# A change to a kernel

A Trainium2 kernel in Tile. Each change is traced through the code before it is run; then its result is given, and at the end why.

## The inputs

The reference program's inputs, by name, type and shape:

~~~text
L0_attn_a_x: float32 [8, 256, 128]
L0_attn_a_w_q: float32 [128, 64]
L0_attn_a_w_k: float32 [128, 64]
L0_attn_a_w_v1: float32 [128, 64]
L0_attn_a_w_v2: float32 [64, 128]
L0_attn_b_W_theta: float32 [32, 128]
L0_attn_b_W_phi: float32 [32, 128]
L0_attn_b_W_g: float32 [128, 128]
L0_ffn_router_w: float32 [8, 128]
L0_ffn_router_b: float32 [8]
L0_ffn_w1: float32 [8, 128, 512]
L0_ffn_b1: float32 [8, 512]
L0_ffn_w2: float32 [8, 512, 128]
L0_ffn_b2: float32 [8, 128]
L0_ffn_gamma: float32 [128]
L0_ffn_beta: float32 [128]
L1_attn_a_q_w: float32 [128, 128]
L1_attn_a_q_b: float32 [128]
L1_attn_a_k_w: float32 [128, 128]
L1_attn_a_k_b: float32 [128]
L1_attn_a_v_w: float32 [128, 256]
L1_attn_a_v_b: float32 [256]
L1_attn_a_g_w: float32 [128, 256]
L1_attn_a_g_b: float32 [256]
L1_attn_a_o_w: float32 [256, 128]
L1_attn_a_o_b: float32 [128]
L1_attn_b_Wq: float32 [128, 128]
L1_attn_b_Aq: float32 [128, 8]
L1_attn_b_Bq: float32 [8, 128]
L1_attn_b_Wk: float32 [128, 128]
L1_attn_b_Ak: float32 [128, 8]
L1_attn_b_Bk: float32 [8, 128]
L1_attn_b_Wv: float32 [128, 128]
L1_attn_b_Av: float32 [128, 8]
L1_attn_b_Bv: float32 [8, 128]
L1_attn_b_Wo: float32 [128, 128]
L1_attn_b_bo: float32 [128]
L1_ffn_w_gate: int32 [384, 128]
L1_ffn_w_up: int32 [384, 128]
L1_ffn_w_down: int32 [128, 384]
~~~

## The kernel

This version passes the check below. Parts that the changes do not touch are left out, as marked.

~~~python
from collections import deque
from contextlib import ExitStack
import numpy as np
import concourse.bass as bass
import concourse.tile as tile
from concourse import mybir
from concourse.masks import make_identity
from concourse._compat import with_exitstack
F32 = mybir.dt.float32
I32 = mybir.dt.int32
AF = mybir.ActivationFunctionType
ALU = mybir.AluOpType
AX = mybir.AxisListType
P = 128
B, S, D = 8, 256, 128
GROUPS = 4
NT = 4
N = NT * P
HEADS = 16
KDIM = 8
VDIM = 16
VONE = VDIM + 1
ONES = VDIM
HV = HEADS * VONE
WORK = 576
EPS = 1e-5
MASKED = -1e30
PE, ACT, DVE, POOL, SP = "pe", "act", "dve", "pool", "sp"
HANDOFF = {PE: 0.3, ACT: 0.2, DVE: 0.2, POOL: 0.25, SP: 2.3}
TABLE_LOAD = 1.3
class Thread:
    def __init__(self, steps, rank, t, last):
        self.steps, self.rank, self.t, self.last = steps, rank, t, last
        self.done, self.joiners = False, []
    def after(self, engine=None):
        return self.t + (HANDOFF[self.last] if self.last not in (None, engine) else 0.0)
class Store:
    def __init__(self, items, strict):
        self.items = [(0.0, n, item) for n, item in enumerate(items)]
        self.waiting, self.strict = [], strict
    def next(self):
        times = sorted(i[0] for i in self.items)
        best = None
        asked = sorted((w for w in self.waiting), key=lambda w: (w[0].rank, w[1]))
        for w in asked:
            if len(times) >= w[2]:
# ... lines 47 to 55 left out
class Plan:
    def __init__(self):
        self.free = {e: 0.0 for e in (PE, ACT, DVE, POOL, SP)}
        self.steps = {e: [] for e in self.free}
        self.stores, self.untils, self.sleeping = [], [], []
        self.table = None
        self.current = None
        self.count = 0
        self.now = 0.0
    def store(self, items, strict=False):
        s = Store(items, strict)
        self.stores.append(s)
        return s
    def spawn(self, steps, rank=None):
        c = self.current
        th = Thread(steps, c.rank if rank is None else rank, c.t if c else 0.0, c.last if c else None)
        self.resume(th, None)
        return th
    def start(self, steps, rank, us):
        def later():
            yield wake(us)
            yield from steps
        self.spawn(later(), rank)
    def put(self, store, *items):
        for item in items:
            self.count += 1
            store.items.append((self.current.after(), self.count, item))
    def resume(self, th, value):
        outer, self.current = self.current, th
# ... lines 85 to 92 left out
        self.current = outer
# ... lines 94 to 98 left out
        elif kind == "get":
            want[1].waiting.append((th, self.count, want[2]))
        elif kind == "join":
            th.join = want[1]
# ... lines 103 to 109 left out
    def joined(self, th):
        if th.join and all(j.done for j in th.join):
            th.t, th.last = max([th.after()] + [j.after() for j in th.join]), None
            th.join = None
            th.ready_to_go = True
            self.go.append(th)
    def run(self):
        self.go = []
        while True:
# ... lines 119 to 121 left out
            if fired:
# ... lines 123 to 125 left out
                self.resume(u[0], None)
                continue
            best = None
            if self.sleeping:
                best = (min(self.sleeping)[0], None, None)
            for e, queue in self.steps.items():
                if queue:
                    start = max(self.free[e], min(q[0] for q in queue))
                    if best is None or start < best[0]:
                        best = (start, e, None)
            for s in self.stores:
                found = s.next()
                if found and (best is None or found[0] < best[0]):
                    best = (found[0], None, s)
            if best is None:
                break
            start, e, s = best
            self.now = max(self.now, start)
            if e is None and s is None:
                nap = min(self.sleeping)
                self.sleeping.remove(nap)
                nap[2].t, nap[2].last = max(nap[2].t, start), None
                self.resume(nap[2], None)
                continue
            if s is not None:
                s.items.sort(key=lambda i: i[:2])
                w = s.next()[1]
                s.waiting.remove(w)
                got = [s.items.pop(0)[2] for _ in range(w[2])]
                w[0].t, w[0].last = start, None
                self.resume(w[0], got[0] if w[2] == 1 else got)
                continue
            able = [q for q in self.steps[e] if q[0] <= start]
            q = min(able, key=lambda q: (q[4] not in (None, self.table), q[1].rank, q[2]))
            _, th, _, us, table = q
            for queue in self.steps.values():
                queue[:] = [r for r in queue if r[1] is not th]
            if table not in (None, self.table):
                us += TABLE_LOAD
                self.table = table
# ... lines 166 to 168 left out
        stuck = [s.waiting for s in self.stores if s.waiting] + self.untils
        assert not stuck, f"the plan is stuck at {self.now}: {stuck}"
def step(engine, us, table=None):
    return ("step", ((engine, us, table),))
def either(*choices):
    return ("step", tuple((e, us, None) for e, us in choices))
def get(store, n=1):
    return ("get", store, n)
def join(threads):
    return ("join", list(threads))
def until(condition):
    return ("until", condition)
def wake(us):
    return ("at", us)
@with_exitstack
def hybrid(ctx: ExitStack, tc: tile.TileContext, t: dict, out: bass.AP):
    nc = tc.nc
    plan = Plan()
    put, spawn = plan.put, plan.spawn
    const = ctx.enter_context(tc.tile_pool(name="const", bufs=1))
    psum = ctx.enter_context(tc.tile_pool(name="psum", bufs=1, space=bass.MemoryType.PSUM))
    def buffer(name, shape, dtype=F32):
        return const.tile(shape, dtype, tag=name, name=name)
    def buffers(name, n, shape):
        return plan.store([buffer(f"{name}{i}", shape) for i in range(n)])
    def load(name, shape, src=None, dtype=F32):
        tl = buffer(f"c_{name}", shape, dtype)
        nc.sync.dma_start(tl, t[name] if src is None else src)
        plan.free[SP] += 0.5
        return tl
    def load_row(name, n):
        tl = buffer(f"c_{name}", [P, n])
        nc.scalar.dma_start(tl, t[name].partition_broadcast(P))
        return tl
# ... lines 203 to 205 left out
    for g in range(GROUPS):
        x.append(buffer(f"x{g}", [P, NT, D]))
    nc.sync.dma_start(x[0], x_in[0])
    a_t = load("a_t", [64, 3, P])
# ... lines 210 to 218 left out
    w_ret_vg = load("r_vg", [P, 512])
    own_head = load("r_own", [P, HEADS, VONE])
    w_ret_o = load("r_o", [P, 2, D], t["r_o"].rearrange("(c p) d -> p c d", p=P))
    wi_gate = load("g_gate", [P, 384], dtype=I32)
# ... lines 223 to 234 left out
    nc.scalar.dma_start(b_ret_qk, t["r_qkb"])
    b_ret_vg = load_row("r_vgb", 512)
    b_ret_o = load_row("r_ob", D)
    b_lora_o = load_row("l_ob", D)
    ident = buffer("ident", [P, P])
    make_identity(nc, ident)
    minus_half = buffer("mhalf", [P, NT])
    nc.gpsimd.memset(minus_half, -0.5)
    causal_add = buffer("causal_add", [P, 3, P])
    nc.gpsimd.memset(causal_add, 0.0)
    for c in (0, 2):
        nc.gpsimd.affine_select(
            out=causal_add[:, c, :], in_=causal_add[:, c, :], compare_op=ALU.is_ge,
            fill=MASKED, base=0, pattern=[[-1, P]], channel_multiplier=1,
        )
    causal_add = causal_add.rearrange("p a b -> p (a b)")
    plan.free[POOL], plan.free[ACT] = 4.5, 8.0
    banks = [psum.tile([P, N], F32, tag=f"bank{i}", name=f"bank{i}") for i in range(4)]
    twins = [psum.tile([P, 2, N], F32, tag=f"twin{i}", name=f"twin{i}") for i in range(2)]
    of_twins = [tw[:, k, :] for tw in twins for k in range(2)]
    bank = plan.store(banks + of_twins, strict=True)
    first_twin, second_twin = plan.store([]), plan.store([])
    work = buffers("work", 31, [P, WORK])
    small = buffers("small", 16, [P, P])
    probs = buffers("probs", 6, [P, 2, N])
    wide = buffers("wide", 4, [P, 2, N])
    r_spread = buffers("r_spread", 2, [P, 4, 2, S])
    l_spread = buffers("l_spread", 2, [P, 4, 2, S])
    r_values = buffers("r_values", 3, [P, 2, HV + KDIM * 2])
    l_values = buffers("l_values", 3, [P, 2, HV + KDIM * 2])
    chunk_mul = buffer("chunk_mul", [P, 64])
    made = {}
    def view(buf, pattern, n=N, **sizes):
        return buf[:, :n].rearrange(pattern, **sizes)
    def flat(tl):
        return tl.rearrange("p a b -> p (a b)")
    def tokens(row, n):
        return row.unsqueeze(1).to_broadcast([P, n, row.shape[1]])
    def spread_over(a, n):
        return a.unsqueeze(2).to_broadcast([P, a.shape[1], n])
    def copied(dst, src, us):
        e = yield either((ACT, us), (DVE, us + 0.1))
        (nc.scalar.copy if e == ACT else nc.vector.tensor_copy)(dst, src)
    def constants():
        yield step(POOL, 1.2)
        for e in range(2):
            half = slice(64 * e, 64 * e + 64)
            nc.gpsimd.memset(chunk_mul[half, :], 1.0)
            nc.gpsimd.affine_select(
                out=chunk_mul[half, :], in_=chunk_mul[half, :], compare_op=ALU.is_ge,
                fill=0.0, base=0, pattern=[[1, 64]], channel_multiplier=-1,
            )
        for store in (r_values, r_spread, l_values, l_spread):
            for _, _, tl in list(store.items):
                if tl.shape[1] == 2:
                    yield step(POOL, 0.6)
                    nc.gpsimd.memset(tl, 1.0)
                else:
                    for c in range(2):
                        yield step(POOL, 0.95)
                        nc.gpsimd.memset(tl[:, :, c, :], float(c))
        made["constants"] = True
    def causal_weights():
        w = buffer("a_w", [P, 2, P])
        ps = yield get(bank)
        yield step(PE, 0.5)
        nc.tensor.matmul(ps[:, :P], a_t[:, 0, :], a_t[:, 1, :], start=True, stop=True)
        nc.tensor.matmul(ps[:, P : 2 * P], a_t[:, 2, :], a_v2, start=True, stop=True)
        yield step(DVE, 0.6)
        nc.vector.tensor_scalar_mul(w[:, 0, :], ps[:, :P], 0.125)
        nc.vector.tensor_copy(w[:, 1, :], ps[:, P : 2 * P])
        put(bank, ps)
        made["causal"] = w
    def linear_weights():
        w = buffer("b_w", [P, P])
        ps = yield get(bank)
        yield step(PE, 0.3)
        nc.tensor.matmul(ps[:, :P], b_tp[:, 1, :], b_tp[:, 0, :], start=True, stop=True)
        yield step(DVE, 0.3)
        nc.vector.tensor_scalar_mul(w, ps[:, :P], float(D**-0.5))
        put(bank, ps)
        made["linear"] = w
    def retention_weights():
        for w in (w_ret_vg, b_ret_vg):
            yield step(DVE, 0.9)
            v = w[:, : HEADS * VDIM].rearrange("p (h d) -> p h d", h=HEADS)
            mean = buffer("r_mean", [P, HEADS]) if w is w_ret_vg else buffer("r_mean_b", [P, HEADS])
            nc.vector.tensor_reduce(mean, v, AX.X, ALU.add)
            nc.vector.scalar_tensor_tensor(
                v, spread_over(mean, VDIM), -1.0 / VDIM, v, ALU.mult, ALU.add
            )
        made["retention"] = True
    def silu_weights():
        ws = []
        for wi in (wi_gate, wi_up, wi_down):
            w = wi.bitcast(F32)
            yield step(DVE, 0.75)
            nc.vector.tensor_copy(w, wi)
            nc.vector.tensor_scalar_mul(w, w, float(np.float32(1.0 / 127.0)))
            ws.append(w)
        made["silu"] = ws
    def softmax_weights():
        w = w_lora
        ps = yield get(bank)
# ... lines 339 to 351 left out
    def layernorm(src, y):
        s = yield get(small)
        stats = view(s, "p (t c) -> p t c", 24, t=NT)
        mv = s[:, 24:32].rearrange("p (t c) -> p t c", t=NT)
# ... lines 356 to 364 left out
        nc.gpsimd.tensor_tensor(shift, shift, rstd, ALU.mult)
        def half(tiles):
            for i in tiles:
                e = yield either((ACT, 0.32), (DVE, 0.4))
                if e == ACT:
# ... lines 370 to 372 left out
                    )
                else:
                    nc.vector.tensor_scalar(
                        y[:, i, :], src[:, i, :], mv[:, i, 0:1], rstd[:, i : i + 1],
                        ALU.subtract, ALU.mult,
                    )
        yield join([spawn(half(range(2 * k, 2 * k + 2))) for k in range(2)])
        put(small, s)
    def transposed(y):
        yT = yield get(work)
        ps = yield get(bank)
        yield step(PE, 0.46)
        for i in range(NT):
            nc.tensor.transpose(ps[:, i * P : (i + 1) * P], y[:, i, :], ident)
        yield from copied(yT[:, :N], ps, 0.6)
        put(bank, ps)
        return yT
    def normalised(g, keep=False):
        y = yield get(work)
        y4 = view(y, "p (t d) -> p t d", t=NT)
        yield from layernorm(x[g], y4)
        yT = yield from transposed(y4)
        if keep:
            return y, y4, yT
        put(work, y)
        return yT
    def add_row_to(g, row):
        yield step(POOL, 1.27)
        nc.gpsimd.tensor_tensor(x[g], x[g], tokens(row, NT), ALU.add)
    def add_to(g, tiles, ps):
        xs = flat(x[g][:, tiles, :])
        yield step(DVE, 0.16 + 0.135 * (tiles.stop - tiles.start))
        nc.vector.tensor_tensor(xs, ps, xs, ALU.add)
    def by_tiles(ps, w, yT, tiles=range(NT)):
        for n, i in enumerate(tiles):
            nc.tensor.matmul(
                ps[:, n * D : (n + 1) * D], yT[:, i * P : (i + 1) * P], w, start=True, stop=True
            )
# ... lines 411 to 414 left out
        def queries():
            ps = yield get(bank)
            yield step(PE, 0.86)
            nc.tensor.matmul(ps, w[:, 0, :], yT[:, :N], start=True, stop=True)
            yield from copied(q[:, :N], ps, 0.6)
            put(bank, ps)
        def value():
            ps = yield get(bank)
            yield step(PE, 0.86)
            by_tiles(ps, w[:, 1, :], yT)
            yield from copied(values[:, :N], ps, 0.6)
            put(bank, ps)
        def sequence(b):
            at = b * S
            v = view(values, "p (t d) -> p t d", t=NT)
            blocks = ((0, 0, P), (P, P, 3 * P))
            p = yield get(work)
            pT = yield get(work)
            s = yield get(small)
            nmax, sums = s[:, 0:2], s[:, 2:4]
            ps = yield get(bank)
            yield step(PE, 0.65)
            for q0, lo, hi in blocks:
                nc.tensor.matmul(
                    ps[:, lo:hi], q[:, at + q0 : at + q0 + P], yT[:, at : at + hi - lo],
                    start=True, stop=True,
                )
            yield step(DVE, 0.56)
            nc.vector.tensor_tensor(p[:, : 3 * P], ps[:, : 3 * P], causal_add, ALU.add)
            put(bank, ps)
            yield step(DVE, 0.69)
            for i, (q0, lo, hi) in enumerate(blocks):
                nc.vector.tensor_reduce(nmax[:, i : i + 1], p[:, lo:hi], AX.X, ALU.max, negate=True)
            yield step(ACT, 1.3, "exp")
            for i, (q0, lo, hi) in enumerate(blocks):
                nc.scalar.activation(
                    p[:, lo:hi], p[:, lo:hi], AF.Exp, bias=nmax[:, i : i + 1],
                    accum_out=sums[:, i : i + 1],
                )
            ps = yield get(bank)
            yield step(PE, 0.34)
            for i in range(3):
                nc.tensor.transpose(ps[:, i * P : (i + 1) * P], p[:, i * P : (i + 1) * P], ident)
            yield from copied(pT[:, : 3 * P], ps[:, : 3 * P], 0.48)
            put(bank, ps)
            put(work, p)
            yield step(DVE, 0.17)
            nc.vector.reciprocal(sums, sums)
            ps = yield get(bank)
            yield step(PE, 0.65)
            nc.tensor.matmul(ps[:, :P], pT[:, :P], v[:, 2 * b, :], start=True, stop=True)
            nc.tensor.matmul(ps[:, P:S], pT[:, P : 2 * P], v[:, 2 * b, :], start=True, stop=False)
            nc.tensor.matmul(
                ps[:, P:S], pT[:, 2 * P : 3 * P], v[:, 2 * b + 1, :], start=False, stop=True
            )
            put(work, pT)
            yield step(DVE, 0.7)
            for i in range(2):
                xs = x[g][:, 2 * b + i, :]
                nc.vector.scalar_tensor_tensor(
                    xs, ps[:, i * P : (i + 1) * P], sums[:, i : i + 1], xs, ALU.mult, ALU.add
                )
            put(bank, ps)
            put(small, s)
# ... lines 479 to 482 left out
        yield join([spawn(sequence(b)) for b in range(2)])
# ... lines 484 to 505 left out
        ps = yield get(bank)
# ... lines 507 to 515 left out
    def ffn_relu(g):
        y, y4, yT = yield from normalised(g, keep=True)
        h = [None] * 4
        def biases():
            yield step(POOL, 1.27)
            nc.gpsimd.tensor_tensor(y4, y4, tokens(b2, NT), ALU.add)
            yield from add_row_to(g, beta)
        def up(c):
            h[c] = yield get(work)
            ps = yield get(bank)
            yield step(PE, 0.86)
            nc.tensor.matmul(ps, w1[:, c * P : (c + 1) * P], yT[:, :N], start=True, stop=True)
            e = yield either((ACT, 0.69), (DVE, 0.75))
            if e == ACT:
                nc.scalar.activation(h[c][:, :N], ps, AF.Relu, bias=b1[:, c : c + 1])
            else:
                nc.vector.tensor_scalar(h[c][:, :N], ps, b1[:, c : c + 1], 0.0, ALU.add, ALU.max)
            put(bank, ps)
# ... lines 534 to 547 left out
        yield join([spawn(up(c)) for c in range(4)] + [adding])
        put(work, yT)
        yield join([spawn(down(range(2 * k, 2 * k + 2))) for k in range(2)])
        put(work, *h)
        yield from layernorm(y4, y4)
# ... lines 553 to 556 left out
        put(work, y)
    def spread_heads(qk, b, spread):
        for i in range(4):
            yield step(SP, 0.5)
            nc.sync.dma_start(
                spread[32 * i : 32 * i + KDIM], qk[32 * i : 32 * i + 32, :, b * S : (b + 1) * S]
            )
    def newton_root(r, a, t):
        nc.vector.tensor_scalar(
            t.bitcast(I32), a.bitcast(I32), 1, None, ALU.logical_shift_right
        )
        nc.vector.tensor_scalar(
            r.bitcast(I32), t.bitcast(I32), -1.0, float(0x5F3759DF), ALU.mult, ALU.add
        )
        for _ in range(3):
            nc.vector.tensor_tensor(t, r, r, ALU.mult)
            nc.vector.scalar_tensor_tensor(t, t, -0.5, a, ALU.mult, ALU.mult)
            nc.vector.scalar_tensor_tensor(r, t, 1.5, r, ALU.add, ALU.mult)
    def retention(g):
        yT = yield from normalised(g)
        yield until(lambda: "retention" in made and "constants" in made)
        adding = spawn(add_row_to(g, b_ret_o))
        def rotated(i):
            part2 = yield get(work)
            a = qk[:, i, :], part2[:, :N]
            ps = yield get(bank, 2)
            def part(k):
                n = 2 * i + k
                yield step(PE, 0.86)
                nc.tensor.matmul(ps[k], w_ret_qk[:, n, :], yT[:, :N], start=True, stop=True)
                yield step(DVE, 0.75)
                nc.vector.scalar_tensor_tensor(
                    a[k].rearrange("p (b s) -> p b s", b=2), ps[k].rearrange("p (b s) -> p b s", b=2),
                    b_ret_qk[:, n : n + 1], tokens(rot_tab[:, n, :], 2), ALU.add, ALU.mult,
                )
                put(bank, ps[k])
            yield join([spawn(part(k)) for k in range(2)])
            e = yield either((POOL, 1.27), (DVE, 0.7))
            (nc.gpsimd if e == POOL else nc.vector).tensor_tensor(a[0], a[0], a[1], ALU.add)
            put(work, part2)
        def values_and_gate(b):
            v = yield get(r_values)
            gate = yield get(work)
            def part(m):
                ps = yield get(bank)
                yield step(PE, 0.86)
                at = b * S + m * P
                nc.tensor.matmul(ps, yT[:, at : at + P], w_ret_vg, start=True, stop=True)
                yield step(DVE, 0.42)
                nc.vector.tensor_tensor(
                    v[:, m, :HV].rearrange("p (h d) -> p h d", h=HEADS)[:, :, :VDIM],
                    ps[:, :256].rearrange("p (h d) -> p h d", h=HEADS),
                    b_ret_vg[:, :256].rearrange("p (h d) -> p h d", h=HEADS), ALU.add,
                )
                yield step(DVE, 0.42)
                nc.vector.tensor_tensor(
                    gate[:, m * 256 : (m + 1) * 256], ps[:, 256:], b_ret_vg[:, 256:], ALU.add
                )
                put(bank, ps)
            yield join([spawn(part(m)) for m in range(2)])
            yield step(ACT, 0.62, "silu")
            nc.scalar.activation(gate[:, :N], gate[:, :N], AF.Silu)
            return v, gate
        def scores(b, s):
            spread = yield get(r_spread)
            yield from spread_heads(qk, b, spread)
            def masked(i, ps):
                yield step(DVE, 0.69)
                nc.vector.tensor_tensor(
                    view(s[i], "p (n q) -> p n q", q=64), ps.rearrange("p (n q) -> p n q", q=64),
                    tokens(chunk_mul, 8), ALU.mult,
                )
                put(bank, ps)
            children = []
            for i2 in range(2):
                ps = yield get(bank, 2)
                yield step(PE, 0.95)
                for jt in range(8):
                    for e in range(2):
                        for n in range(2):
                            rows = slice(32 * (2 * i2 + n), 32 * (2 * i2 + n) + 32)
                            at = (jt % 2) * P + 64 * e
                            nc.tensor.matmul(
                                ps[n][64 * e : 64 * e + 64, 64 * jt : 64 * jt + 64],
                                spread[rows, jt // 2, 1, at : at + 64],
                                spread[rows, jt // 2, 0, at : at + 64], start=True, stop=True,
                            )
                children += [spawn(masked(2 * i2 + n, ps[n])) for n in range(2)]
            put(r_spread, spread)
            yield join(children)
        def states(b, v, state):
            kT = yield get(work)
            ps = yield get(bank)
            yield step(PE, 0.24)
            for m in range(2):
                at = b * S + m * P
                nc.tensor.transpose(ps[:, m * P : (m + 1) * P], qk[:, 1, at : at + P], ident)
            yield from copied(kT[:, : 2 * P], ps[:, : 2 * P], 0.37)
            put(bank, ps)
            def own(n, ps):
                yield step(DVE, 0.44)
                nc.vector.tensor_tensor(
                    view(state[n], "p (h d) -> p h d", HV, h=HEADS),
                    ps[:, :HV].rearrange("p (h d) -> p h d", h=HEADS), own_head, ALU.mult,
                )
                put(bank, ps)
            children = []
            for chunks in ((0, 1), (2,)):
                ps = yield get(bank, len(chunks))
                ps = ps if len(chunks) > 1 else [ps]
                yield step(PE, 0.5)
                for n, to in zip(chunks, ps):
                    m, rows = n // 2, slice(64 * (n % 2), 64 * (n % 2) + 64)
                    nc.tensor.matmul(
                        to[:, :HV], kT[rows, m * P : (m + 1) * P], v[rows, m, :HV],
                        start=True, stop=True,
                    )
                children += [spawn(own(n, to)) for n, to in zip(chunks, ps)]
            yield join(children)
            put(work, kT)
            for n in range(1, 3):
                yield step(POOL, 0.75)
                nc.gpsimd.tensor_tensor(
                    state[n][:, :HV], state[n][:, :HV], state[n - 1][:, :HV], ALU.add
                )
        def weighted(b, m, s, v, state, o, sq):
            ps = yield get(bank)
            yield step(PE, 0.5)
            for e in range(2):
                if m + e > 0:
                    at = b * S + m * P + 64 * e
                    nc.tensor.matmul(
                        ps[64 * e : 64 * e + 64, :HV], qk[:, 0, at : at + 64],
                        state[2 * m + e - 1][:, :HV], start=True, stop=False,
                    )
            for h0 in range(0, HEADS, 4):
                yield step(PE, 0.66)
                for h in range(h0, h0 + 4):
                    for e in range(2):
                        half = slice(64 * e, 64 * e + 64)
                        alone = m + e == 0
                        at = 64 * (h // 4 * 2 + m)
                        nc.tensor.matmul(
                            ps[half, VONE * h : VONE * (h + 1)], s[h % 4][half, at : at + 64],
                            v[half, m, VONE * h : VONE * (h + 1)], start=alone,
                            stop=alone or h == HEADS - 1,
                        )
            yield from copied(o[:, m * HV : (m + 1) * HV], ps[:, :HV], 0.39)
            yield step(ACT, 0.4)
            nc.scalar.activation(sq[:, m * HV : (m + 1) * HV], ps[:, :HV], AF.Square)
            put(bank, ps)
        def finished(b, o, sq, gate):
            st = yield get(small)
            of, sf = (view(a, "p (h d) -> p h d", 2 * HV, d=VONE) for a in (o, sq))
            den, var, root, tmp = (st[:, 32 * n : 32 * n + 32] for n in range(4))
            yield step(DVE, 1.15)
            nc.vector.tensor_scalar(
                den, sf[:, :, VDIM], 1.0, float(VDIM * EPS), ALU.max, ALU.mult
            )
            nc.vector.tensor_reduce(var, sf[:, :, :VDIM], AX.X, ALU.add)
            nc.vector.tensor_tensor(var, var, den, ALU.add)
            put(work, sq)
            yield step(DVE, 2.2)
            newton_root(root, var, tmp)
            y = yield get(work)
            yield step(DVE, 0.7)
            nc.vector.scalar_tensor_tensor(
                view(y, "p (h d) -> p h d", d=VDIM), of[:, :, :VDIM], float(VDIM**0.5),
                spread_over(root, VDIM), ALU.mult, ALU.mult,
            )
            put(work, o)
            put(small, st)
            yield step(POOL, 1.27)
            nc.gpsimd.tensor_tensor(y[:, :N], y[:, :N], gate[:, :N], ALU.mult)
            put(work, gate)
            oT = yield get(work)
            ps = yield get(bank)
            yield step(PE, 0.46)
            for c in range(2):
                for m in range(2):
                    nc.tensor.transpose(
                        ps[:, c * S + m * P : c * S + (m + 1) * P],
                        y[:, m * 256 + c * P : m * 256 + (c + 1) * P], ident,
                    )
            put(work, y)
            yield from copied(oT[:, :N], ps, 0.6)
            put(bank, ps)
            ps = yield get(bank)
            yield step(PE, 0.86)
            for m in range(2):
                for c in range(2):
                    nc.tensor.matmul(
                        ps[:, m * D : (m + 1) * D],
                        oT[:, c * S + m * P : c * S + (m + 1) * P], w_ret_o[:, c, :],
                        start=(c == 0), stop=(c == 1),
                    )
            put(work, oT)
            yield from add_to(g, slice(2 * b, 2 * b + 2), ps[:, : 2 * D])
            put(bank, ps)
        def sequence(b):
            v, gate = yield from values_and_gate(b)
            s = yield get(work, 4)
            state = yield get(work, 3)
            yield join([spawn(scores(b, s)), spawn(states(b, v, state))])
            o = yield get(work)
            sq = yield get(work)
            yield join([spawn(weighted(b, m, s, v, state, o, sq)) for m in range(2)])
            put(work, *s, *state)
            put(r_values, v)
            yield from finished(b, o, sq, gate)
        qk = yield get(wide)
        yield join([spawn(rotated(i)) for i in range(2)])
        yield join([spawn(sequence(b)) for b in range(2)] + [adding])
        put(work, yT)
        put(wide, qk)
    def ffn_silu(g):
        yT = yield from normalised(g)
        yield until(lambda: "silu" in made)
        w_gate, w_up, w_down = made["silu"]
        h = [None] * 3
        def up(c):
            cols = slice(c * P, (c + 1) * P)
            h[c] = yield get(work)
            ps = yield get(bank, 2)
            def second():
                yield step(PE, 0.86)
                nc.tensor.matmul(ps[1], w_up[:, cols], yT[:, :N], start=True, stop=True)
            yield step(PE, 0.86)
            nc.tensor.matmul(ps[0], w_gate[:, cols], yT[:, :N], start=True, stop=True)
            child = spawn(second())
            yield step(ACT, 0.6, "silu")
            nc.scalar.activation(h[c][:, :N], ps[0], AF.Silu)
            put(bank, ps[0])
            yield join([child])
            yield step(DVE, 0.7)
            nc.vector.tensor_tensor(h[c][:, :N], ps[1], h[c][:, :N], ALU.mult)
            put(bank, ps[1])
        def down(tiles):
            ps = yield get(bank)
            for n, i in enumerate(tiles):
                yield step(PE, 0.66)
                for c in range(3):
                    nc.tensor.matmul(
                        ps[:, n * D : (n + 1) * D], h[c][:, i * P : (i + 1) * P], w_down[:, c, :],
                        start=(c == 0), stop=(c == 2),
                    )
            yield from add_to(g, slice(tiles.start, tiles.stop), ps[:, : 2 * D])
            put(bank, ps)
        yield join([spawn(up(c)) for c in range(3)])
        put(work, yT)
        yield join([spawn(down(range(2 * k, 2 * k + 2))) for k in range(2)])
        put(work, *h)
    class Sequence:
        pass
    firsts, seconds = deque(), deque()
    todo = {"sequences": 2 * GROUPS, "groups": GROUPS}
    def place(h):
        return slice(32 * (h % 4), 32 * (h % 4) + 32), h // 4
    def pairs_of_scores():
        yield until(lambda: firsts)
        halves = yield get(bank, 8)
        put(bank, *[b for b in halves if not any(b is h for h in of_twins)])
        put(first_twin, twins[0])
        put(second_twin, twins[1])
        while todo["sequences"]:
            yield until(lambda: firsts or seconds or not todo["sequences"])
            if not (firsts or seconds):
                break
            one = firsts.popleft() if firsts else None
            two = None
            if seconds:
                n = 0
                if one and len(seconds) > 1 and seconds[0][1] // 2 == seconds[1][1] // 2:
                    n = int(seconds[0][1] % 2 == one[1] % 2)
                two = seconds[n]
                del seconds[n]
            plan.current.rank = min(a[0].g for a in (one, two) if a)
            if one:
                ps1 = yield get(first_twin)
            if two:
                ps2 = yield get(second_twin)
            yield step(PE, 0.9)
            for n in range(2):
                for k in range(2):
                    if one:
                        seq, h2 = one
                        rows, j = place(2 * h2 + k)
                        nc.tensor.matmul(
                            ps1[:, k, n * S : (n + 1) * S],
                            seq.spread[rows, j, 0, n * P : (n + 1) * P],
                            seq.spread[rows, j, 1, :], start=True, stop=True,
                        )
                    if two:
                        seq, h2 = two
                        rows, j = place(2 * h2 + k)
                        nc.tensor.matmul(
                            ps2[:, k, n * S : (n + 1) * S],
                            seq.spread[rows, j, 1, n * P : (n + 1) * P],
                            seq.spread[rows, j, 0, :], start=True, stop=True,
                        )
            if one:
                spawn(maxima(*one, ps1), rank=one[0].g)
            if two:
                two[0].scored += 1
                if two[0].scored == HEADS // 2:
                    put(l_spread, two[0].spread)
                spawn(exponentials(*two, ps2), rank=two[0].g)
        put(bank, *of_twins)
    def maxima(seq, h2, ps):
        half = h2 // 4
        if h2 % 4 == 0:
            seq.nmax[half] = yield get(small)
        nmax = seq.nmax[half][:, :16].rearrange("p (j i m) -> p j i m", i=4, j=2)
        yield step(DVE, 1.23)
        nc.vector.tensor_reduce(
            nmax[:, h2 % 4 // 2, 2 * (h2 % 2) : 2 * (h2 % 2) + 2, :],
            ps.rearrange("p k (m s) -> p k m s", m=2), AX.X, ALU.max, negate=True,
        )
        put(first_twin, ps)
        if h2 % 4 < 3:
            return
        rows = yield get(small)
        ps = yield get(bank)
        yield step(PE, 0.12)
        nc.tensor.transpose(ps[:16, :P], seq.nmax[half][:, :16], ident)
        put(small, seq.nmax[half])
        yield from copied(rows[:16, :], ps[:16, :P], 0.25)
        put(bank, ps)
        for j in range(2):
            yield step(SP, 0.5)
            nc.sync.dma_start(
                seq.spread[KDIM:P:32, 2 * half + j, 0, :], rows[8 * j : 8 * j + 8, :]
            )
        put(small, rows)
        yield wake(plan.current.after())
        seconds.extend((seq, 4 * half + n) for n in range(4))
        if half == 0:
            seq.parts = []
        seq.parts.append(spawn(weighted(seq, half)))
    def exponentials(seq, h2, ps):
        p = yield get(probs)
        yield step(ACT, 1.05, "exp")
        nc.scalar.activation(flat(p), flat(ps), AF.Exp)
        put(second_twin, ps)
        seq.p[h2] = (p, plan.current.after())
    def weighted(seq, half):
        yield until(lambda: all(4 * half + n in seq.p for n in range(4)))
        o = yield get(bank)
        for n in range(2):
            pair = [4 * half + 2 * n + k for k in range(2)]
            plan.current.t = max([plan.current.t] + [seq.p[h2][1] for h2 in pair])
            yield step(PE, 0.9)
            for c in range(2):
                for k in range(2):
                    for h2 in pair:
                        h = 2 * h2 + k
                        i, j = h % 4, h // 4
                        nc.tensor.matmul(
                            o[32 * i : 32 * (i + 1), (j % 2) * S : (j % 2 + 1) * S],
                            seq.v[:, c, VONE * h : VONE * h + 32],
                            seq.p[h2][0][:, k, c * S : (c + 1) * S], start=(c == 0), stop=(c == 1),
                        )
            put(probs, *[seq.p[h2][0] for h2 in pair])
        oT = yield get(work)
        yield from copied(oT[:, :N], o, 0.6)
        put(bank, o)
        ps = yield get(bank)
        yield step(PE, 0.46)
        for m in range(2):
            for j in range(2):
                nc.tensor.transpose(
                    ps[:, (2 * m + j) * P : (2 * m + j + 1) * P],
                    oT[:, j * S + m * P : j * S + (m + 1) * P], ident,
                )
        put(work, oT)
        rsum = yield get(small)
        yield step(DVE, 0.56)
        of = ps.rearrange("p (h c) -> p h c", c=32)
        nc.vector.reciprocal(rsum[:, :16], of[:, :, ONES])
        nc.vector.tensor_tensor(
            view(seq.y, "p (m h d) -> p m h d", 2 * D, m=2, d=KDIM)[
                :, :, 8 * half : 8 * half + 8, :
            ],
            of[:, :, :KDIM].rearrange("p (m h) d -> p m h d", m=2),
            spread_over(rsum[:, :16], KDIM).rearrange("p (m h) d -> p m h d", m=2), ALU.mult,
        )
        put(bank, ps)
        put(small, rsum)
    def softmax_attention(g):
        yT = yield from normalised(g)
        yield until(lambda: "softmax" in made and "constants" in made)
        w = made["softmax"]
        adding = spawn(add_row_to(g, b_lora_o))
        def projected(i):
            ps = yield get(bank)
            yield step(PE, 0.86)
            nc.tensor.matmul(ps, w[:, i, :], yT[:, :N], start=True, stop=True)
            yield from copied(qk[:, i, :], ps, 0.6)
            put(bank, ps)
        def sequence(b):
            seq = Sequence()
            seq.g, seq.nmax, seq.p, seq.scored, seq.parts = g, {}, {}, 0, []
            seq.spread = yield get(l_spread)
            yield step(SP, 0.5)
            nc.sync.dma_start(
                seq.spread[KDIM:P:32, :, 0, :], seq.spread[KDIM + 1 : P : 32, :, 0, :]
            )
            yield from spread_heads(qk, b, seq.spread)
            landed = plan.current.after()
            seq.v = yield get(l_values)
            ps = yield get(bank)
            yield step(PE, 0.45)
            by_tiles(ps, w[:, 2, :], yT, range(2 * b, 2 * b + 2))
            yield step(ACT, 0.4)
            for m in range(2):
                nc.scalar.copy(
                    seq.v[:, m, :HV].rearrange("p (h d) -> p h d", d=VONE)[:, :, :KDIM],
                    ps[:, m * D : (m + 1) * D].rearrange("p (h d) -> p h d", d=KDIM),
                )
            put(bank, ps)
            seq.y = yield get(work)
            yield wake(max(landed, plan.current.after()))
            firsts.extend((seq, h2) for h2 in range(HEADS // 2))
            yield until(lambda: len(seq.parts) == 2)
            yield join(seq.parts)
            todo["sequences"] -= 1
            put(l_values, seq.v)
            oT = yield get(work)
            ps = yield get(bank)
            yield step(PE, 0.24)
            for m in range(2):
                nc.tensor.transpose(
                    ps[:, m * P : (m + 1) * P], seq.y[:, m * D : (m + 1) * D], ident
                )
            put(work, seq.y)
            yield from copied(oT[:, :S], ps[:, :S], 0.37)
            put(bank, ps)
            ps = yield get(bank)
            yield step(PE, 0.45)
            by_tiles(ps, w_lora_o, oT, range(2))
            put(work, oT)
            yield from add_to(g, slice(2 * b, 2 * b + 2), ps[:, : 2 * D])
            put(bank, ps)
        qk = yield get(wide)
        yield join([spawn(projected(i)) for i in range(2)])
        yield join([spawn(sequence(b)) for b in range(2)] + [adding])
        put(work, yT)
        put(wide, qk)
    def layers(g):
        yield from causal_attention(g)
        yield from ffn_relu(g)
        yield from linear_attention(g)
        yield from ffn_relu(g)
        yield from retention(g)
        yield from ffn_silu(g)
        yield from softmax_attention(g)
        yield from ffn_silu(g)
        for k in range(2):
            yield step(SP, 0.5)
            nc.sync.dma_start(x_out[g][:, 2 * k : 2 * k + 2, :], x[g][:, 2 * k : 2 * k + 2, :])
    LAST = GROUPS
    plan.start(causal_weights(), LAST, 5.0)
    for g in range(GROUPS):
        plan.start(layers(g), g, 4.0 + 1.5 * g)
    plan.start(constants(), LAST, 8.0)
    plan.start(linear_weights(), LAST, 16.0)
    plan.start(retention_weights(), LAST, 22.0)
    plan.start(silu_weights(), LAST, 24.0)
    plan.start(softmax_weights(), LAST, 24.0)
    plan.start(pairs_of_scores(), 0, 0.0)
    plan.run()
    return plan
def _retention_tables():
    idx = np.arange(S, dtype=np.float32)
    half = (1.0 / np.power(10000.0, np.linspace(0.0, 1.0, KDIM // 2))).astype(np.float32)
    angle = (idx[None, :] * np.repeat(half, 2)[:, None]).astype(np.float64)
    sign = np.where(np.arange(KDIM) % 2 == 0, -1.0, 1.0)[:, None]
    cos, sin = np.cos(angle), np.sin(angle) * sign
    m = np.arange(S, dtype=np.float64)
    tab = np.empty((HEADS, KDIM, 4, S))
    for h in range(HEADS):
        log_decay = np.log1p(-(2.0 ** (-5.0 - h)))
        norm = np.sqrt(np.cumsum(np.exp(m * log_decay)))
# ... lines 1040 to 1044 left out
def _by_head_rows():
    i, r, j = np.meshgrid(np.arange(4), np.arange(KDIM), np.arange(4), indexing="ij")
    return (KDIM * (4 * j + i) + r).reshape(P)
def _layout(i):
    def swapped(a):
        return a.reshape(*a.shape[:-1], -1, 2)[..., ::-1].reshape(a.shape)
    q, qb, k, kb = (i[f"L1_attn_a_{n}"] for n in ("q_w", "q_b", "k_w", "k_b"))
    rows = _by_head_rows()
    q, qs, k, ks = (a[..., rows] for a in (q, swapped(q), k, swapped(k)))
    qb, qbs, kb, kbs = (a[rows] for a in (qb, swapped(qb), kb, swapped(kb)))
    lora = {"q": rows, "k": rows, "v": np.arange(D)}
    own = np.repeat(rows[:, None] // KDIM == np.arange(HEADS), VONE, 1)
    return {
        "x": i["L0_attn_a_x"].reshape(B * S, D),
# ... lines 1059 to 1071 left out
        "r_vg": np.concatenate([i["L1_attn_a_v_w"], i["L1_attn_a_g_w"]], 1),
        "r_own": own.reshape(P, HEADS, VONE).astype(np.float32),
        "r_vgb": np.concatenate([i["L1_attn_a_v_b"], i["L1_attn_a_g_b"]]),
        "r_o": i["L1_attn_a_o_w"],
# ... lines 1076 to 1085 left out
def kernel(**inputs):
# ... lines 1087 to 1090 left out
    for name, a in _layout({k: np.asarray(v) for k, v in inputs.items()}).items():
        a = np.ascontiguousarray(a)
        arrays[f"in_{name}"] = a
        t[name] = nc.dram_tensor(
            f"in_{name}", a.shape, mybir.dt.from_np(a.dtype), kind="ExternalInput"
        ).ap()
    out = nc.dram_tensor("out", (B, S, D), F32, kind="ExternalOutput").ap()
# ... lines 1098 to 1102 left out
~~~

## The check

Each version is built for the chip and then run in the instruction-level simulator with its race detector on. The run must end, and the outputs must be finite and agree with the reference within bounds. A version can fail by a data race, a semaphore race, a deadlock, NaN or inf, wrong values, a read of memory that it has not written, or a refusal by the build. The simulator fills memory that was never written with NaN and refuses most reads of bytes that still belong to an earlier tile. Tile gives a tile its slot at its first write; tiles of one tag take their slots in the order in which the code first writes them, while other ready work may be reordered; a deadlock over slots is found when the kernel is built.

## Change 1, to the kernel above

~~~diff
--- before.py
+++ after.py
@@ -253,11 +253,11 @@
     twins = [psum.tile([P, 2, N], F32, tag=f"twin{i}", name=f"twin{i}") for i in range(2)]
     of_twins = [tw[:, k, :] for tw in twins for k in range(2)]
     bank = plan.store(banks + of_twins, strict=True)
-    first_twin, second_twin = plan.store([]), plan.store([])
-    work = buffers("work", 31, [P, WORK])
+    twin = plan.store([])
+    work = buffers("work", 29, [P, WORK])
     small = buffers("small", 16, [P, P])
     probs = buffers("probs", 6, [P, 2, N])
-    wide = buffers("wide", 4, [P, 2, N])
+    wide = buffers("wide", 5, [P, 2, N])
     r_spread = buffers("r_spread", 2, [P, 4, 2, S])
     l_spread = buffers("l_spread", 2, [P, 4, 2, S])
     r_values = buffers("r_values", 3, [P, 2, HV + KDIM * 2])
@@ -679,9 +679,30 @@
                 nc.gpsimd.tensor_tensor(
                     state[n][:, :HV], state[n][:, :HV], state[n - 1][:, :HV], ALU.add
                 )
-        def weighted(b, m, s, v, state, o, sq):
-            ps = yield get(bank)
-            yield step(PE, 0.5)
+        def within(s, v, of):
+            ps = yield get(bank, 2)
+            for m in range(2):
+                yield step(PE, 0.8)
+                for j in range(4):
+                    for i in range(4):
+                        for e in range(2):
+                            half = slice(64 * e, 64 * e + 64)
+                            at, h = 64 * (2 * j + m), 4 * j + i
+                            nc.tensor.matmul(
+                                ps[e][32 * i : 32 * i + 32, 64 * (4 * m + j) : 64 * (4 * m + j + 1)],
+                                v[half, m, VONE * h : VONE * h + 32], s[i][half, at : at + 64],
+                                start=True, stop=True,
+                            )
+            def kept(e):
+                yield from copied(
+                    of.rearrange("p m (j e q) -> p (m j) e q", j=4, e=2)[:, :, e, :],
+                    ps[e].rearrange("p (n q) -> p n q", q=64), 0.62,
+                )
+                put(bank, ps[e])
+            yield join([spawn(kept(e)) for e in range(2)])
+        def weighted(b, m, of, state, o, sq):
+            ps = yield get(bank)
+            yield step(PE, 1.0)
             for e in range(2):
                 if m + e > 0:
                     at = b * S + m * P + 64 * e
@@ -689,18 +710,14 @@
                         ps[64 * e : 64 * e + 64, :HV], qk[:, 0, at : at + 64],
                         state[2 * m + e - 1][:, :HV], start=True, stop=False,
                     )
-            for h0 in range(0, HEADS, 4):
-                yield step(PE, 0.66)
-                for h in range(h0, h0 + 4):
-                    for e in range(2):
-                        half = slice(64 * e, 64 * e + 64)
-                        alone = m + e == 0
-                        at = 64 * (h // 4 * 2 + m)
-                        nc.tensor.matmul(
-                            ps[half, VONE * h : VONE * (h + 1)], s[h % 4][half, at : at + 64],
-                            v[half, m, VONE * h : VONE * (h + 1)], start=alone,
-                            stop=alone or h == HEADS - 1,
-                        )
+            turn = ident.rearrange("p (i c) -> p i c", i=4)[:, :, :VONE]
+            for j in range(4):
+                for e in range(2):
+                    nc.tensor.matmul(
+                        ps[64 * e : 64 * e + 64, 4 * VONE * j : 4 * VONE * (j + 1)],
+                        of[:, m, P * j + 64 * e : P * j + 64 * e + 64], turn,
+                        start=(m + e == 0), stop=(m + e == 0 or j == 3),
+                    )
             yield from copied(o[:, m * HV : (m + 1) * HV], ps[:, :HV], 0.39)
             yield step(ACT, 0.4)
             nc.scalar.activation(sq[:, m * HV : (m + 1) * HV], ps[:, :HV], AF.Square)
@@ -757,12 +774,17 @@
             v, gate = yield from values_and_gate(b)
             s = yield get(work, 4)
             state = yield get(work, 3)
-            yield join([spawn(scores(b, s)), spawn(states(b, v, state))])
+            summing = spawn(states(b, v, state))
+            yield join([spawn(scores(b, s)), summing])
+            of = yield get(wide)
+            yield from within(s, v, of)
+            put(work, *s)
+            put(r_values, v)
             o = yield get(work)
             sq = yield get(work)
-            yield join([spawn(weighted(b, m, s, v, state, o, sq)) for m in range(2)])
-            put(work, *s, *state)
-            put(r_values, v)
+            yield join([spawn(weighted(b, m, of, state, o, sq)) for m in range(2)])
+            put(work, *state)
+            put(wide, of)
             yield from finished(b, o, sq, gate)
         qk = yield get(wide)
         yield join([spawn(rotated(i)) for i in range(2)])
@@ -816,70 +838,60 @@
         yield until(lambda: firsts)
         halves = yield get(bank, 8)
         put(bank, *[b for b in halves if not any(b is h for h in of_twins)])
-        put(first_twin, twins[0])
-        put(second_twin, twins[1])
+        put(twin, *twins)
         while todo["sequences"]:
             yield until(lambda: firsts or seconds or not todo["sequences"])
-            if not (firsts or seconds):
+            chosen = []
+            for queue, of_keys in ((firsts, 0), (seconds, 1), (firsts, 0), (seconds, 1)):
+                for n in range(min(2, len(queue))):
+                    if len(chosen) == 2 or any(h2 % 2 == queue[n][1] % 2 for _, _, h2 in chosen):
+                        continue
+                    if n and queue[0][1] // 2 != queue[1][1] // 2:
+                        continue
+                    chosen.append((of_keys, *queue[n]))
+                    del queue[n]
+                    break
+            if not chosen:
                 break
-            one = firsts.popleft() if firsts else None
-            two = None
-            if seconds:
-                n = 0
-                if one and len(seconds) > 1 and seconds[0][1] // 2 == seconds[1][1] // 2:
-                    n = int(seconds[0][1] % 2 == one[1] % 2)
-                two = seconds[n]
-                del seconds[n]
-            plan.current.rank = min(a[0].g for a in (one, two) if a)
-            if one:
-                ps1 = yield get(first_twin)
-            if two:
-                ps2 = yield get(second_twin)
+            plan.current.rank = min(seq.g for _, seq, _ in chosen)
+            ps = yield get(twin, len(chosen))
+            ps = ps if len(chosen) > 1 else [ps]
             yield step(PE, 0.9)
             for n in range(2):
                 for k in range(2):
-                    if one:
-                        seq, h2 = one
+                    for (of_keys, seq, h2), to in zip(chosen, ps):
                         rows, j = place(2 * h2 + k)
                         nc.tensor.matmul(
-                            ps1[:, k, n * S : (n + 1) * S],
-                            seq.spread[rows, j, 0, n * P : (n + 1) * P],
-                            seq.spread[rows, j, 1, :], start=True, stop=True,
+                            to[:, k, n * S : (n + 1) * S],
+                            seq.spread[rows, j, of_keys, n * P : (n + 1) * P],
+                            seq.spread[rows, j, 1 - of_keys, :], start=True, stop=True,
                         )
-                    if two:
-                        seq, h2 = two
-                        rows, j = place(2 * h2 + k)
-                        nc.tensor.matmul(
-                            ps2[:, k, n * S : (n + 1) * S],
-                            seq.spread[rows, j, 1, n * P : (n + 1) * P],
-                            seq.spread[rows, j, 0, :], start=True, stop=True,
-                        )
-            if one:
-                spawn(maxima(*one, ps1), rank=one[0].g)
-            if two:
-                two[0].scored += 1
-                if two[0].scored == HEADS // 2:
-                    put(l_spread, two[0].spread)
-                spawn(exponentials(*two, ps2), rank=two[0].g)
+            for (of_keys, seq, h2), to in zip(chosen, ps):
+                if of_keys:
+                    seq.scored += 1
+                    if seq.scored == HEADS // 2:
+                        put(l_spread, seq.spread)
+                spawn((exponentials if of_keys else maxima)(seq, h2, to), rank=seq.g)
         put(bank, *of_twins)
     def maxima(seq, h2, ps):
         half = h2 // 4
-        if h2 % 4 == 0:
-            seq.nmax[half] = yield get(small)
-        nmax = seq.nmax[half][:, :16].rearrange("p (j i m) -> p j i m", i=4, j=2)
+        flat_nmax = seq.nmax[:, 16 * half : 16 * half + 16]
+        nmax = flat_nmax.rearrange("p (j i m) -> p j i m", i=4, j=2)
         yield step(DVE, 1.23)
         nc.vector.tensor_reduce(
             nmax[:, h2 % 4 // 2, 2 * (h2 % 2) : 2 * (h2 % 2) + 2, :],
             ps.rearrange("p k (m s) -> p k m s", m=2), AX.X, ALU.max, negate=True,
         )
-        put(first_twin, ps)
-        if h2 % 4 < 3:
+        put(twin, ps)
+        seq.found[half] += 1
+        if seq.found[half] < 4:
             return
         rows = yield get(small)
         ps = yield get(bank)
         yield step(PE, 0.12)
-        nc.tensor.transpose(ps[:16, :P], seq.nmax[half][:, :16], ident)
-        put(small, seq.nmax[half])
+        nc.tensor.transpose(ps[:16, :P], flat_nmax, ident)
+        if sum(seq.found) == 8:
+            put(small, seq.nmax)
         yield from copied(rows[:16, :], ps[:16, :P], 0.25)
         put(bank, ps)
         for j in range(2):
@@ -890,14 +902,12 @@
         put(small, rows)
         yield wake(plan.current.after())
         seconds.extend((seq, 4 * half + n) for n in range(4))
-        if half == 0:
-            seq.parts = []
         seq.parts.append(spawn(weighted(seq, half)))
     def exponentials(seq, h2, ps):
         p = yield get(probs)
         yield step(ACT, 1.05, "exp")
         nc.scalar.activation(flat(p), flat(ps), AF.Exp)
-        put(second_twin, ps)
+        put(twin, ps)
         seq.p[h2] = (p, plan.current.after())
     def weighted(seq, half):
         yield until(lambda: all(4 * half + n in seq.p for n in range(4)))
@@ -955,7 +965,7 @@
             put(bank, ps)
         def sequence(b):
             seq = Sequence()
-            seq.g, seq.nmax, seq.p, seq.scored, seq.parts = g, {}, {}, 0, []
+            seq.g, seq.found, seq.p, seq.scored, seq.parts = g, [0, 0], {}, 0, []
             seq.spread = yield get(l_spread)
             yield step(SP, 0.5)
             nc.sync.dma_start(
@@ -975,6 +985,7 @@
                 )
             put(bank, ps)
             seq.y = yield get(work)
+            seq.nmax = yield get(small)
             yield wake(max(landed, plan.current.after()))
             firsts.extend((seq, h2) for h2 in range(HEADS // 2))
             yield until(lambda: len(seq.parts) == 2)
~~~

### Trace

1. Hunks in order.
   - Stores: `first_twin, second_twin` become one `twin`; `work` goes 31→29, `wide` 4→5.
   - Retention: new `within` (two PSUM banks, `of`); `weighted` reads `of` and a view of `ident`.
   - Retention `sequence`: takes `of` from `wide`, frees `s` and `v` earlier.
   - `pairs_of_scores`: picks up to two items of opposite parity and takes `twin`.
   - `maxima`: one `seq.nmax` with 16 columns per half, counter `seq.found`. `exponentials` returns to `twin`.
   - Softmax `sequence`: sets `found` and takes `seq.nmax` early.

2. Space. One `work` buffer is 576·4 = 2304 B, so two fewer free 4608 B per partition. One more `wide` is 2·512·4 = 4096 B. The net is 512 B less. PSUM allocation is unchanged: 4 banks plus 2 twins of 2 banks.

3. Operands of `within`. `v[half, m, VONE * h : VONE * h + 32]` at h=0 is columns 0–31, at h=7 119–150, at h=15 255–287. `r_values` has 272+16 = 288 columns, so the last slice ends at the edge. Columns 272–287 are not written by `values_and_gate`; `nc.gpsimd.memset(tl, 1.0)` writes them, and retention waits for `"constants" in made`. Are they NaN, then? No, they hold 1.0. K is 64 rows and M is 32 columns, output at partitions 32i: starts of 0/64 for rows and 0/32/64/96 for columns are legal.

4. Does `within` index the scores correctly? `scores` writes block `64 * jt` of `s[i]`, with keys on partitions and queries on columns, jt // 2 = j and jt % 2 = m. `at = 64 * (2 * j + m)` is that block. For m=1, j=2, i=3, e=1: head 11, block 5, partitions 64–127, output `ps[1][96:128, 384:448]`. The product is v transposed times s, so rows are value columns and columns are queries. It matches the removed term, transposed.

5. Row tiles. Rows 0–63 and 64–127 are different row tiles and may run together. The Trainium skill's PSUM page says two row tiles writing one bank × quadrant at once raise a collision. Here e chooses both the row tile and the bank, `ps[e]`, and `get(bank, 2)` gives distinct banks. Even if both are halves of one twin, each is 2 KiB. The four i in one bank are in different quadrants, so `start=True` clears only its own quadrant's bits; nothing accumulates there.

6. `kept` writes `of` viewed as [P, 8, 2, 64]. Strides for m and j are 512 and 128, and 4·128 = 512, so `(m j)` merges. Block n = 4m+j comes from `ps[e]` column 64n. For m=1, j=3, e=1 the destination is column 448 of plane 1. All 128 partitions were written by the four i, and both e cover every column. Both copies are joined before `weighted`.

7. `weighted`. `turn` is ident as [128, 4, 17], element (32i+c, i, c) = 1. `of[:, m, P*j+64*e : ...]` is 128×64. Output is 64×68 at column 68j: element (q, i, c) = of[32i+c, q], which lands at 17(4j+i)+c. Rows 17–31 of each group hold the next head's products, finite, and are multiplied by zero. At j=3 the span is 204–271, inside HV=272. The moving operand is 3-D with 68 elements per partition against a 2-D output of 68; the counts of elements agree.

8. Accumulation flags. For m=0, e=0 every j has `start=True`; each clears bits in quadrants 0–1, and no later matmul adds there, so earlier columns keep their data. For e=1 the state matmul starts over 0–271 in quadrants 2–3, then the four j add. With m=1 both halves start from state matmuls first. The PSUM page makes different quadrants of a bank independent, so e=0's starts do not harm e=1. All these matmuls have K=128, thus one row tile.

9. Lifetimes. `states` is joined together with `scores`; `within` emits every PE read of `s` and `v` before `put(work, *s)` and `put(r_values, v)`. `of` is returned after both `weighted` threads. Tile orders later writers behind those reads.

10. Could `wide` lock? Each retention group holds one for `qk` and asks one or two for `of`. Four groups with one each leave one, which each sequence returns after `weighted`. Nothing between needs another `wide`. How many `linear_attention` and `causal_attention` use is in left-out lines.

11. Could 29 `work` buffers lock? A retention sequence before held gate, 4, 3, then `o`, `sq`: 10 at that point. Now `s` is freed before `o` and `sq`: the largest is gate+4+3+kT = 9. With `yT` a group of two sequences falls from 21 to 19. Store arbitration (`next`) is partly left out, so a full plan cannot be formed. No cycle follows from the printed lines.

12. `pairs_of_scores`. For firsts 0..7 and no seconds: first pass takes h2=0, third pass takes h2=1 (parity differs). Then 2 and 3. With firsts [4,5], seconds [0,1]: takes 4 from firsts; seconds n=0 has equal parity, n=1 is parity 1 and 0//2 equals 1//2, so 1 is taken. `range` is fixed before `del`, and `break` follows at once. With any item, n=0 is accepted while `chosen` is empty, so the break occurs only at the end. `place` gives rows 0/32 to even h2, 64/96 to odd; each k has its own bank in `to`, so each bank has one row tile. `of_keys` 0 and 1 reproduce the two old operand orders.

13. Can both twins wait on `probs`? Two exponentials may hold both while six `probs` are out. Seconds come in blocks of four and swaps stay within a pair. With Z's four and A's two out, Z's `weighted` returns pairs after its PE steps, needing banks and no twin. Two free buffers serve both waiters. No cycle is found.

14. `maxima` may run out of order. Is the fourth reduce always emitted before the transpose? `seq.found[half] += 1` follows each reduce, and only the fourth proceeds. Columns 16half..16half+15 are disjoint, and `rows[8*j:8*j+8]` keeps its layout.

15. `if sum(seq.found) == 8: put(small, seq.nmax)` comes after three waits: `get(small)`, `get(bank)` and the PE step. Can half 0 see 8 as well? It would need four more reduces of half 1, at least 4·1.23 = 4.9 µs of DVE plan time, to pass while half 0 waits. Then the buffer would be returned twice and could be shared, giving wrong values. Half 0 asked first at the same rank, for one bank and a 0.12 µs PE step; usual bank holds are 1–2 µs. The plan is deterministic, but its full timing cannot be run on paper, so this stays a possibility.

16. Softmax `sequence`: `seq.nmax` is taken before `firsts.extend`, so the name exists at first use. `parts` starts as [] and gets one entry per half in either order. `l_spread` is returned at `scored == 8`, after all key products are emitted, which follows all firsts.

17. Weighing. The new arithmetic, flags, banks and bounds agree. The residual risks are the double return of `seq.nmax` under a long bank stall, and a stuck plan with 29 `work` buffers. Neither follows from printed lines. The riskiest new access is the two-row-tile write in `within`, closed by `ps[e]`. The forecast is a pass.

Verdict before the run: it passes the check (chance of passing: 77 in 100).

### Result

The version produced NaN or inf.

~~~text
NonfiniteError: dt.float32@twin0_142_set:[[1024, 128], [1, 1024]]_acted has 94 nonfinite elements, 0.07171630859375%
~~~

## Trying a fix

Step 15's double return likely fits: `twin0`, 1024 columns on 128 partitions, is the `Exp` input in `exponentials`; 94 nonfinite of 131072 results is 0.0717 percent, as overwritten maxima would give. A repair can count transposes emitted, because `seq.found` counts reduces.

~~~diff
--- before.py
+++ after.py
@@ -891,5 +891,6 @@
         yield step(PE, 0.12)
         nc.tensor.transpose(ps[:16, :P], flat_nmax, ident)
-        if sum(seq.found) == 8:
+        seq.turned += 1
+        if seq.turned == 2:
             put(small, seq.nmax)
         yield from copied(rows[:16, :], ps[:16, :P], 0.25)
@@ -967,4 +968,5 @@
             seq = Sequence()
             seq.g, seq.found, seq.p, seq.scored, seq.parts = g, [0, 0], {}, 0, []
+            seq.turned = 0
             seq.spread = yield get(l_spread)
             yield step(SP, 0.5)
~~~

Each half emits one transpose, so `seq.turned` reaches 2 once, after both reads of `seq.nmax`; the buffer goes back once, whichever half runs first. Space is unchanged. A sequence may hold its `small` buffer longer, but `l_values` limits such holders to 3 of 16. What remains is a shifted plan, a stuck store in left-out lines, or a second fault behind the overflow. A pass is likely. Chance of passing: 85 in 100.

The patched version passed the check.

The run bears out that the release test was the fault, since only that test and its counter changed, and where only the later half sees 8 both versions do the same. It does not show which half returned the buffer early, or whether the overflow came from overwritten maxima or from two later owners sharing the twice-returned buffer. The patched version was not run on a chip. The patch cures the fault and takes back no part of the change. The other returns of `small` buffers in the printed lines each lie in one thread, so none needs mending.

## Why change 1 failed

The rule comes from the code: a buffer may go back to its store once, after its last reader has been emitted. Before the change each half had its own `seq.nmax[half]`, returned once by the one thread that passed `if h2 % 4 < 3`.

With one buffer for both halves, the half that returns it first may leave the other with its transpose still to emit. Tile keeps the emitted accesses in order, so no race is reported; the contents are simply another owner's. The maxima enter the scores only through `seq.spread[KDIM:P:32, ...]`, and `AF.Exp` has no bias, so a wrong row can overflow. `seq.turned += 1` follows each transpose with no yield before its test. A chip would execute the same wrong dataflow, so it is harmed too (not run).

The trace in hindsight. Step 15 found the exact lines and the double return, though not that the first return can come before the other half's transpose, then let them go: "Half 0 asked first at the same rank, for one bank and a 0.12 µs PE step; usual bank holds are 1–2 µs." No printed line bounds that wait.

After `put(twin, *twins)` only the four single banks remain in `bank`. `asked` is sorted by rank first, so a later group's half can wait behind earlier groups. The rest of `next` is left out, so which wait let both halves see 8 is not shown. Softmax `weighted` keeps `o` over two 0.9 µs steps plus a copy. Half 1's scores and reduces meanwhile take twins, PE and DVE, and no bank. So 4.9 µs is no safeguard, and the guard itself never excluded two threads seeing 8.

Step 15 expected wrong values; it did not follow the maximum into the unbiased `AF.Exp`. Step 17 then ranked this as residual and named `within` the riskiest access. The second risk it listed, a plan stuck with 29 `work` buffers, did not arise: the patched version keeps 29 and passes. Step 3 also miscounts harmlessly: at h=15 the slice is columns 255–286, one column short of the edge of the 288. Step 7's "next head's products" does not hold for head 15, whose rows 17–31 come from the padding of 1.0; they are finite too.

To carry over. When concurrent threads share one buffer, check that it is returned exactly once, after every thread's last access has been emitted. A join of the threads does this; so does a counter of emitted last accesses that is tested with no yield after its increment. Do not close such a gap with an estimated wait.
